# A change to a kernel

A Trainium2 kernel in raw Bass. Each change is traced through the code before it is run; then its result is given, and at the end why.

## The inputs

The reference program's inputs, by name, type and shape:

~~~text
L0_attn_inputs: float32 [8, 512, 256]
L0_attn_W_qkv: float32 [256, 4096]
L0_attn_W_out: float32 [2048, 256]
L0_ffn_alpha: float32 []
L0_ffn_w_gate: float32 [256, 8]
L0_ffn_b_gate: float32 [8]
L0_ffn_W1m: float32 [256, 1024]
L0_ffn_b1m: float32 [1024]
L0_ffn_W2m: float32 [1024, 256]
L0_ffn_b2m: float32 [256]
L0_ffn_W1e: float32 [8, 256, 1024]
L0_ffn_b1e: float32 [8, 1024]
L0_ffn_W2e: float32 [8, 1024, 256]
L0_ffn_b2e: float32 [8, 256]
L1_attn_W_write: float32 [256, 256]
L1_attn_W_read: float32 [256, 256]
L1_attn_decay: float32 [4]
L1_attn_log_alpha: float32 [4]
L1_ffn_g1: float32 [256]
L1_ffn_g2: float32 [256]
L1_ffn_wq: float32 [256, 256]
L1_ffn_wk: float32 [256, 64]
L1_ffn_wv: float32 [256, 64]
L1_ffn_wo: float32 [256, 256]
L1_ffn_gate: float32 [256, 4]
L1_ffn_w1: float32 [4, 256, 768]
L1_ffn_w2: float32 [4, 768, 256]
L1_ffn_w3: float32 [4, 256, 768]
~~~

## The kernel

This version passes the check below. Parts that the changes do not touch are left out, as marked.

~~~python
from contextlib import ExitStack
import concourse.bass as bass
import numpy as np
from concourse import mybir
F32 = mybir.dt.float32
F32R = mybir.dt.float32r
U32 = mybir.dt.uint32
ALU = mybir.AluOpType
ACT = mybir.ActivationFunctionType
AX = mybir.AxisListType
ds = bass.ds
P = 128
B, S, D = 8, 512, 256
KT = D // P
TT = S // P
T = B * S
EPS_LN = 1e-5
BIG = 1e30
KVH = 16
HD = 64
def hold(ctx, nc, spent=None):
    def sb(name, shape, dt=F32):
        return ctx.enter_context(nc.sbuf_tensor(name, shape, dt))
    def ps(name, shape=(P, 512)):
        return ctx.enter_context(nc.psum_tensor(name, list(shape), F32))
    def sem(name):
        held = ctx.enter_context(nc.semaphore(name))
        if spent is not None:
            spent.append(held)
        return held
# ... lines 31 to 38 left out
SLOTS = 3
NF = 1 + TOP
# ... lines 41 to 44 left out
        sb, ps, sem = hold(ctx, nc, spent)
# ... lines 46 to 57 left out
        at = sb("gt_at", [B, 8], U32)
# ... lines 59 to 71 left out
        cleared = sem("ln_cleared")
        turned = sem("ln_turned")
        high = sem("ln_high")
        low = sem("ln_low")
        loaded = sem("gt_loaded")
        chain = sem("gt_chain")
        exped = sem("gt_exped")
# ... lines 79 to 214 left out
        sb, ps, sem = hold(ctx, nc)
# ... lines 216 to 222 left out
        hidden = sb("nw_h", [P, SLOTS, S])
# ... lines 224 to 501 left out
def head_attention_phase(nc, w_heads, wo_heads, slopes, ident, xh, xl, acc, xh_dram, xl_dram, row_sb, coef_sb,
                         rows_dram, coef_dram, rows, coef, w1_all, w2_all, w1_early, w2_early, early_loaded, spent):
    with ExitStack() as ctx:
        sb, ps, sem = hold(ctx, nc, spent)
        rel = sb("at_rel", [P, S])
        slope_sb = sb("at_slope", [P, 2 * KVH])
        bias = sb("at_bias", [P, 2, S])
# ... lines 509 to 518 left out
        pT = [sb(f"at_pT{i}", [P, 2, TT, S]) for i in range(2)]
        nmax = sb("at_nmax", [P, 2 * TT])
# ... lines 521 to 534 left out
        consts = sem("at_consts")
# ... lines 536 to 545 left out
        exped = sem("at_exped")
# ... lines 547 to 560 left out
        def ahead(t, qt):
# ... lines 562 to 574 left out
        def _(sp):
# ... lines 576 to 593 left out
            row = sp.value_load(rows[0:1, 0:1], min_val=0, max_val=E0)
# ... lines 595 to 617 left out
        def _(pool):
# ... lines 619 to 621 left out
            pool.affine_select(out=rel[:], in_=rel[:], compare_op=ALU.is_ge, fill=BIG, base=S - P,
                               pattern=[[-1, S]], channel_multiplier=1).then_inc(consts, 1)
# ... lines 624 to 627 left out
            def scale(t, qt):
# ... lines 629 to 656 left out
        def _(act):
# ... lines 658 to 666 left out
            def exps(n, u):
                N = (u // 2 + 1) * P
                act.wait_ge(masked, n * 8 + (u + 3))
                act.activation(p_sb[:, u, 0:N], p_sb[:, u, 0:N], ACT.Exp, bias=nmax[:, u:u + 1],
                               scale=-1.0, accum_out=total[:, u:u + 1]).then_inc(exped, 1)
# ... lines 672 to 701 left out
        def _(dve):
# ... lines 703 to 729 left out
            def mask(n, u):
                N = (u // 2 + 1) * P
# ... lines 732 to 790 left out
        def _(pe):
# ... lines 792 to 829 left out
            def score(n, par, u, between=None, late=None):
                N = (u // 2 + 1) * P
                at = slice(u // 2 * P, u // 2 * P + P)
                pe.wait_ge(masked, n * 8 + (u + 2))
                for i, (q, k) in enumerate([(0, 0), (1, 0), (0, 1)]):
                    if i == 1 and between is not None:
                        between()
                    if i == 2 and late is not None:
                        turnable(*late)
                        if late[1] == 0:
                            turned_out(late[0] + (-1))
                    for h in range(2):
                        rows = slice(HD * h, HD * h + HD)
                        ins = pe.matmul(s_ps[h][:, 0:N], qst[par][rows, q, at], k_twice[par][rows, k, 0:N],
                                        start=(i == 0), stop=(i == 2))
                        if i == 2:
                            ins.then_inc(scored, 1)
            def turn(qt):
                for h in range(2):
                    for k in range(qt + 1):
                        for half in range(2):
                            rows = slice(HD * half, HD * half + HD)
# ... lines 852 to 913 left out
def recurrence_phase(nc, x1_dram, w_write, w_read, decay, log_alpha, ident, y, r1, s_dram):
    with ExitStack() as ctx:
        sb, ps, sem = hold(ctx, nc)
# ... lines 917 to 928 left out
        ahead = sb("rc_ahead", [P, S])
# ... lines 930 to 944 left out
        cleared = sem("rc_cleared")
# ... lines 946 to 966 left out
        def row(vector):
# ... lines 968 to 971 left out
        def _(sp):
            sp.dma_start(gam[:], row(decay)).then_inc(w_loaded, 16)
            sp.dma_start(la[:], row(log_alpha)).then_inc(w_loaded, 16)
# ... lines 975 to 994 left out
        def _(pool):
            pool.iota(ahead[:], [[1, S]], base=-1, channel_multiplier=-1,
                      allow_small_or_imprecise_dtypes=True).then_inc(pool_chain, 1)
            for h in range(RH):
                pool.wait_ge(act_chain, 3 + h)
                pool.affine_select(out=factor[:, h, :], in_=factor[:, h, :], compare_op=ALU.is_ge, fill=0.0,
                                   base=-1, pattern=[[1, S]], channel_multiplier=-1).then_inc(pool_chain, 1)
        @block.scalar
        def _(act):
            def roots(n):
                act.wait_ge(var_done, n * TT + TT)
                act.activation(std[:, 0, :], mv[:, :, 1], ACT.Sqrt, bias=eps[:, 0:1]).then_inc(std_done, 1)
            def rms(n):
                act.wait_ge(normed, n * TT + TT)
                for i in range(TT):
                    act.activation(squares[:, i, :], y[:, n * TT + i, :], ACT.Square,
                                   accum_out=sq_sum[:, i:i + 1]).then_inc(squared, 1)
# ... lines 1012 to 1014 left out
                act.activation(std[:, 1, :], sq_sum[:], ACT.Sqrt, scale=1.0 / D, bias=eps[:, 1:2]).then_inc(rms_done, 1)
            def take_turn(n, k):
                act.wait_ge(turned, KT * n + k + 1)
                act.activation(yT[n % 2][:, k, 1:S + 1], n_ps[k][:], ACT.Copy).then_inc(turn_out, 1)
            def take_values(n, half):
                act.wait_ge(valued, 2 * n + half + 1)
                act.activation(v[n % 2][:, 2 * half:2 * half + 2, :].rearrange("p i d -> p (i d)"), n_ps[half][:],
                               ACT.Copy).then_inc(value_out, 1)
            def take_read(n, g):
                act.wait_ge(read, 2 * n + g + 1)
                act.activation(readT[:, g, :], r_ps[g][:], ACT.Copy).then_inc(read_out, 1)
            act.wait_ge(w_loaded, 64)
            act.activation(gam[:], gam[:], ACT.Exp, scale=-1.0).then_inc(act_chain, 1)
# ... lines 1028 to 1033 left out
            act.wait_ge(cleared, 1)
# ... lines 1035 to 1054 left out
        def _(dve):
# ... lines 1056 to 1089 left out
            ins.then_inc(cleared, 1)
            dve.wait_ge(pool_chain, 1)
            dve.tensor_scalar(ahead[:], ahead[:], 0.0, None, ALU.max).then_inc(dve_chain, 1)
            dve.wait_ge(act_chain, 1)
            dve.tensor_scalar(gam[:], gam[:], 1.0, None, ALU.add).then_inc(dve_chain, 1)
# ... lines 1095 to 1126 left out
        def _(pe):
# ... lines 1128 to 1144 left out
            def dots(n, g, t):
# ... lines 1146 to 1148 left out
                for h in range(2):
                    rows = slice(HD * h, HD * h + HD)
                    pe.matmul(d_ps[t % 2][h][:, 0:WIDTHS[t]], yT[n % 2][rows, g, P * t:P * t + P],
                              yT[n % 2][rows, g, 1 + P * t:1 + S], start=True, stop=True).then_inc(dotted, 1)
            def reads(n, g, i):
# ... lines 1154 to 1158 left out
                for h in range(2):
                    head = 2 * g + h
# ... lines 1161 to 1212 left out
QH = 16
QD = D // QH
KV1 = 4
REP = QH // KV1
VP = 32
# ... lines 1218 to 1224 stand in the diff
QUARTER = P // 4
def q_features():
    m, block, half, h, r = np.ix_(range(2), range(2), range(2), range(4), range(QD // 2))
    return (m * P + block * 64 + h * QD + half * (QD // 2) + r).reshape(-1)
def rope_tables():
    inv = (1.0 / 10000.0 ** (np.arange(0, QD, 2, dtype=np.float32) / np.float32(QD))).astype(np.float32)
# ... lines 1231 to 1233 left out
    sin[:QD // 2] *= -1.0
    d = q_features()[0:P] % QD
# ... lines 1236 to 1249 left out
def attention_phase(nc, w_proj, w_out, g1, ropes, spreads, ident, y, r1, recip_dram):
    with ExitStack() as ctx:
        sb, ps, sem = hold(ctx, nc)
# ... lines 1253 to 1255 left out
        rope = sb("aa_rope", [P, 3, S])
        spread = sb("aa_spread", [P, 2, 4, P], F32R)
        hidden = sb("aa_hidden", [P, S])
        xrT = sb("aa_xrT", [P, KT, S])
# ... lines 1260 to 1272 stand in the diff
        shares = sb("aa_shares", [P, S])
        oT = sb("aa_oT", [P, 2, S])
        nmax = sb("aa_nmax", [P, 2, TT, REP])
# ... lines 1276 to 1283 stand in the diff
        m_ps = [ps(f"aa_m_ps{i}") for i in range(2)]
# ... lines 1285 to 1292 stand in the diff
        dve_out = sem("aa_dve_out")
        act_out = sem("aa_act_out")
        exchanged = [sem(f"aa_exchanged{m}") for m in range(2)]
        q_turned = sem("aa_q_turned")
        k_turned = sem("aa_k_turned")
        k_low = sem("aa_k_low")
        scored = sem("aa_scored")
        masked = sem("aa_masked")
        parted = sem("aa_parted")
# ... lines 1302 to 1307 stand in the diff
        totals_in = sem("aa_totals_in")
        inverted = sem("aa_inverted")
        recip_out = sem("aa_recip_out")
        shares_in = sem("aa_shares_in")
        normed = sem("aa_normed")
# ... lines 1313 to 1333 stand in the diff
        ORDER.extend((B - 1, name) for name in ("out0", "out1"))
        PLACE = {job: i for i, job in enumerate(ORDER)}
        BY_ACT = [name[0] in "Mkpqx" and name != "kk" for _, name in ORDER]
        def bank_of(n, name):
            return m_ps[PLACE[n, name] % 2]
        def made_by(n, name):
            return PLACE[n, name] + 1
        def out_by(i):
            return BY_ACT[0:i + 1].count(BY_ACT[i])
        def group_of(n, s):
            return n * KV1 + s // REP
        @block.sync
        def _(sp):
            for to, src in ((g1_sb, g1), (wp, w_proj.rearrange("(k p) n -> p k n", p=P))):
                sp.dma_start(to[:], src).then_inc(loaded, 16)
# ... lines 1349 to 1360 stand in the diff
                    to, of = QUARTER * block, QUARTER * (block ^ 1)
                    sp.dma_start(turn2[to:to + QUARTER, m, :], turn1[of:of + QUARTER, m, :]).then_inc(exchanged[m], 16)
            def place(G):
                n, g = divmod(G, KV1)
                sp.wait_ge(act_out, out_by(PLACE[n, f"M{g}"]))
                for h in range(REP):
                    at = 64 * (h % 2) + M_ROW
                    sp.dma_start(q_all[n % 2][at:at + 2, 2 * g + h // 2, :].bitcast(F32),
                                 minusT[2 * h:2 * h + 2, :]).then_inc(placed, 16)
            def pack(G):
                pair, low = G // 2, 64 * (G % 2)
                sp.wait_ge(o_out, G + 1)
                sp.dma_start(totals[:], o_sb[QD:P:VP, :].rearrange("h (j c) -> h j c", c=QD)).then_inc(totals_in, 16)
                if pair >= 2:
                    sp.wait_ge(normed, pair - 1)
                for h in range(REP):
                    at = low + QD * h
                    sp.dma_start(o_packed[pair % 2][at:at + QD, :], o_sb[VP * h:VP * h + QD, :]).then_inc(packed, 16)
            def spread_out(G):
                pair, low = G // 2, 64 * (G % 2)
                sp.wait_ge(inverted, G + 1)
                sp.dma_start(recip_dram[G % 2].rearrange("h (j c) -> (h j) c", c=QD), recip[:]).then_inc(recip_out, 16)
# ... lines 1383 to 1385 left out
                sp.dma_start(shares[low:low + 64, :], recip_dram[G % 2].rearrange("(h a) c -> h a c", a=1)
                             .broadcast_to([REP, QD, S])).then_inc(shares_in, 16)
# ... lines 1388 to 1393 left out
            for G in range(GROUPS):
                if G + 2 < GROUPS:
                    place(G + 2)
                n, g = divmod(G + 1, KV1)
                if g == 0 and n + 1 < B:
                    exchange(n + 1, 0)
                pack(G)
                if g == 0 and n + 1 < B:
                    exchange(n + 1, 1)
# ... lines 1403 to 1409 stand in the diff
            sp.wait_ge(shares_in, 16 * GROUPS)
# ... lines 1411 to 1431 stand in the diff
                pool.tensor_tensor(turn1[low, 2, :], turn1[low, 2, :], turn2[low, 2, :], ALU.add).then_inc(k_turned, 1)
# ... lines 1433 to 1450 stand in the diff
                pool.tensor_tensor(q_parts[low, m, 1, :], turn1[high, m, :], q_parts[high, m, 1, :].bitcast(F32), ALU.subtract)\
# ... lines 1452 to 1479 stand in the diff
            def take_x(n, k):
                act.wait_ge(made, made_by(n, f"x{k}"))
                act.activation(xrT[:, k, :], bank_of(n, f"x{k}")[:], ACT.Copy, scale=g1_sb[:, k:k + 1]).then_inc(act_out, 1)
            def take_raw(n, m):
                act.wait_ge(made, made_by(n, f"q{m}"))
                act.activation(turn1[:, m, :], bank_of(n, f"q{m}")[:], ACT.Copy).then_inc(act_out, 1)
            def take_minus(n, g):
                act.wait_ge(made, made_by(n, f"M{g}"))
                if n * KV1 + g > 0:
                    act.wait_ge(placed, 16 * REP * (n * KV1 + g))
                act.activation(minusT, bank_of(n, f"M{g}")[0:2 * REP, :], ACT.Copy).then_inc(act_out, 1)
            def take_o(G):
                act.wait_ge(weighed, G + 1)
                if G > 0:
                    act.wait_ge(packed, 16 * REP * G)
                    act.wait_ge(totals_in, 16 * G)
                act.activation(o_sb[:], o_ps[:], ACT.Copy).then_inc(o_out, 1)
            def take(job):
                if job and job[1][0] == "x":
                    take_x(job[0], int(job[1][1]))
                if job and job[1][0] == "q":
                    take_raw(job[0], int(job[1][1]))
                if job and job[1][0] == "M":
                    take_minus(job[0], int(job[1][1]))
                if job and job[1][0] == "k" and job[1] != "kk":
                    take_k(job[0], int(job[1][1]))
                if job and job[1][0] == "p":
# ... lines 1507 to 1513 stand in the diff
                    G = group_of(n, s)
                    exps(n, s, 0)
                    take(late)
                    exps(n, s, 1)
                    take(side_job(n, s, 0))
                    exps(n, s, 2)
                    late = side_job(n, s, 1)
                    if s % REP == 2 and G > 0:
# ... lines 1522 to 1524 left out
        def _(dve):
            low, high = slice(0, P // 2), slice(P // 2, P)
            def make_xr(n, i):
                if n > 0:
                    dve.wait_ge(q_turned, 14 * (n - 1) + 7 * (i // 2) + 7)
                dve.tensor_scalar(xr[:, i, :], y[:, n * TT + i, :], r1[:, n * TT + i:n * TT + i + 1], None, ALU.mult)\
                    .then_inc(xr_made, 1)
            def take_k(n):
                dve.wait_ge(made, made_by(n, "kk"))
                bank = bank_of(n, "kk")
                dve.tensor_tensor(turn1[low, 2, :], bank[low, :], rope[low, 2, :], ALU.mult)
                dve.tensor_tensor(turn2[low, 2, :], bank[high, :], rope[high, 2, :], ALU.mult).then_inc(dve_out, 1)
            def take_v(n):
                dve.wait_ge(made, made_by(n, "v"))
                dve.tensor_copy(v[n % 2][:, :, :, 0:QD], bank_of(n, "v")[:, 0:TT * KV1 * QD]
                                .rearrange("p (i g d) -> p i g d", g=KV1, d=QD)).then_inc(dve_out, 1)
            def low_k(n):
                dve.wait_ge(k_turned, 2 * n + 2)
                dve.tensor_tensor(kk[high, :], turn1[low, 2, :], kk[low, :].bitcast(F32), ALU.subtract).then_inc(k_low, 1)
            def take_out(n, half):
                dve.wait_ge(made, made_by(n, f"out{half}"))
# ... lines 1546 to 1556 stand in the diff
                if G > 0:
                    dve.wait_ge(made, made_by((G - 1) // KV1, f"M{(G - 1) % KV1}"))
                dve.tensor_scalar(minus[:, :, :, 0], nmax[:, G % 2], -1.0, None, ALU.mult).then_inc(parted, 1)
                dve.wait_ge(parted, 2 * G + 1)
                dve.scalar_tensor_tensor(out=minus[:, :, :, 1], in0=nmax[:, G % 2], scalar=-1.0,
# ... lines 1562 to 1568 left out
            def norm(pair):
                dve.wait_ge(packed, 32 * REP * (pair + 1))
                dve.wait_ge(shares_in, 32 * (pair + 1))
                if pair >= 2:
                    dve.wait_ge(made, made_by(pair // 2 - 1, "out1"))
                dve.tensor_tensor(oT[:, pair % 2, :], o_packed[pair % 2][:], shares[:], ALU.mult).then_inc(normed, 1)
            def take(job):
                if not job:
                    return
                n, name = job
                if name == "kk":
                    take_k(n)
                if name == "v":
                    take_v(n)
                if name[0:3] == "out":
                    take_out(n, int(name[3]))
            for i in range(TT):
                make_xr(0, i)
            for i in range(2):
# ... lines 1588 to 1607 stand in the diff
            for n in range(B):
                for s in range(STEPS1):
                    G, h = group_of(n, s), s % REP
# ... lines 1611 to 1617 stand in the diff
                        invert(G - 2)
# ... lines 1619 to 1631 stand in the diff
            take_out(B - 1, 0)
            take_out(B - 1, 1)
        @block.tensor
        def _(pe):
            def bank_free(n, name):
                i = PLACE[n, name] - 2
                if i >= 0:
                    pe.wait_ge(act_out if BY_ACT[i] else dve_out, out_by(i))
            def turn_x(n, k):
                pe.wait_ge(xr_made, n * TT + TT)
                bank_free(n, f"x{k}")
                for i in range(TT):
# ... lines 1644 to 1650 stand in the diff
                    ins = pe.matmul(bank_of(n, name)[:], wp[:, k, PROJ[name]:PROJ[name] + P], xrT[:, k, :],
                                    start=(k == 0), stop=(k == KT - 1))
                ins.then_inc(made, 1)
            def project_v(n):
                bank_free(n, "v")
                W = KV1 * QD
                for i in range(TT):
                    for k in range(KT):
                        ins = pe.matmul(bank_of(n, "v")[:, i * W:i * W + W], xrT[:, k, i * P:i * P + P],
                                        wp[:, k, PROJ["v"]:PROJ["v"] + W], start=(k == 0), stop=(k == KT - 1))
                ins.then_inc(made, 1)
            def spread_k(n, g):
                bank_free(n, f"k{g}")
                pe.wait_ge(k_low, n + 1)
                pe.matmul(bank_of(n, f"k{g}")[:], spread[:, 1, g, :], kk[:], start=True, stop=True).then_inc(made, 1)
            def spread_q(n, i):
                bank_free(n, f"p{i}")
                m, pair_of = divmod(i, 4)
                pe.wait_ge(q_turned, 14 * n + 7 * m + 7)
                pe.matmul(bank_of(n, f"p{i}")[:], spread[:, 0, pair_of, :], q_parts[:, m, pair_of // 2, :], start=True, stop=True)\
                    .then_inc(made, 1)
            def turn_minus(n, g):
                bank_free(n, f"M{g}")
                pe.wait_ge(parted, 2 * (n * KV1 + g) + 2)
                for i in range(TT):
                    ins = pe.transpose(bank_of(n, f"M{g}")[0:2 * REP, i * P:i * P + P],
                                       minus[:, i].rearrange("p h c -> p (h c)").bitcast(F32), ident[:])
                ins.then_inc(made, 1)
            def project_out(n, half):
                pe.wait_ge(normed, 2 * n + 2)
                bank_free(n, f"out{half}")
                for i in range(2):
                    at = (2 * half + i) * P
                    for pair in range(2):
                        ins = pe.matmul(bank_of(n, f"out{half}")[:, i * D:i * D + D], oT[:, pair, at:at + P], wo[:, pair, :],
                                        start=(pair == 0), stop=(pair == 1))
# ... lines 1687 to 1723 stand in the diff
                    ins = pe.matmul(o_ps[VP * h:VP * h + VP, k * P:S], v[n % 2][:, k, g, :],
                                    pT[G % 2][:, h, BLOCK_AT[k]:BLOCK_AT[k] + S - k * P], start=(k == 0), stop=(k == TT - 1))
                if k == TT - 1:
                    ins.then_inc(weighed, 1)
            def side(job):
                if not job:
                    return
                n, name = job
                if name[0] == "x":
                    turn_x(n, int(name[1]))
                if name == "kk" or name[0] == "q":
                    project(n, name)
                if name == "v":
                    project_v(n)
                if name[0] == "k" and name != "kk":
                    spread_k(n, int(name[1]))
                if name[0] == "p":
                    spread_q(n, int(name[1]))
                if name[0] == "M":
                    turn_minus(n, int(name[1]))
                if name[0:3] == "out":
                    project_out(n, int(name[3]))
            turn_x(0, 0)
            turn_x(0, 1)
            pe.wait_ge(loaded, 32)
            for name in ("kk", "q0"):
                side((0, name))
# ... lines 1751 to 1780 stand in the diff
                        weigh(G - 1, 2)
# ... lines 1782 to 1793 stand in the diff
                project_out(B - 1, half)
E1 = 4
H1 = 3 * D
M1 = H1 // P
RING1 = 3
CH = 2
NT = B * TT
TILES = (CH * T + E1 * (S - 1)) // S
# ... lines 1802 to 1824 left out
        at = t * TT + i
        pool.indirect_dma_start(xg[:, i, :], None, rows_dram, bass.IndirectOffsetOnAxis(places[:, at:at + 1], 0))\
            .then_inc(got, 16)
def routing_phase(nc, g2, gate, tables, ident, y, w1, w3, w2, w13_raw, w2_raw, w_loaded, owner, places, shares, xg, got,
# ... lines 1829 to 1831 left out
    with ExitStack() as ctx:
        sb, ps, sem = hold(ctx, nc)
# ... lines 1834 to 1851 left out
        late = sb("rt_late", [1, TILES, E1 - 1])
# ... lines 1853 to 1857 left out
        part = sb("rt_part", [P, 2, CH, NT])
# ... lines 1859 to 1878 left out
        exped = sem("rt_exped")
# ... lines 1880 to 1925 left out
        def _(act):
            def root(b):
# ... lines 1928 to 1931 left out
                act.activation(rms[:], sq_sum[:], ACT.Sqrt, scale=1.0 / D, bias=eps[:, 0:1]).then_inc(rooted, 1)
# ... lines 1933 to 1938 left out
            act.activation(prob[:], prob[:], ACT.Exp).then_inc(exped, 1)
        @block.vector
        def _(dve):
# ... lines 1942 to 1963 left out
            count = [1]
            def link(ins):
                count[0] += 1
                ins.then_inc(chain, 1)
                dve.wait_ge(chain, count[0])
# ... lines 1969 to 1977 left out
            dve.wait_ge(exped, 1)
# ... lines 1979 to 2092 left out
def expert_phase(nc, w1, w3, w2, g2, w13_raw, w2_raw, w_loaded, ident, y, owner, places, shares, xg, got, rows_dram,
                 acc_dram, x1_dram, s_dram, out_dram):
    with ExitStack() as ctx:
        sb, ps, sem = hold(ctx, nc)
# ... lines 2097 to 2101 left out
        hid = sb("ex_hid", [P, RING1, S])
        hh, hl = (sb(f"ex_h{x}", [P, RING1, S], F32R) for x in "hl")
        o_sb = [sb(f"ex_o{i}", [P, TT, D]) for i in range(2)]
        a_ps = [ps(f"ex_a_ps{i}") for i in range(2)]
        b_ps = [ps(f"ex_b_ps{i}") for i in range(2)]
# ... lines 2107 to 2187 left out
        def _(act):
# ... lines 2189 to 2200 left out
            def take_out(t):
# ... lines 2202 to 2204 left out
                for i in range(2):
                    act.activation(o_sb[t % 2][:, i, :], o_ps[0][:, i * D:i * D + D], ACT.Copy,
                                   scale=shares[:, t * TT + i:t * TT + i + 1]).then_inc(taken_a, 1)
# ... lines 2208 to 2328 left out
def recurrent_kernel(nc, x, w_heads, wo_heads, slopes, w_gate, b_gate, alpha, w1_all, w2_all, b1_all, b2_all, w_write,
# ... lines 2330 to 2339 left out
    with ExitStack() as whole:
        sb, _, _ = hold(whole, nc)
        ident = sb("ident", [P, P])
        spent = []
        with ExitStack() as layer0:
            sb, _, _ = hold(layer0, nc)
            xsum = sb("xsum", [P, KT, B])
            rows = sb("rows", [1, B * NF], U32)
# ... lines 2348 to 2436 left out
~~~

## The check

Each version is built for the chip and then run in the instruction-level simulator with its race detector on. The run must end, and the outputs must be finite and agree with the reference within bounds. A version can fail by a data race, a semaphore race, a deadlock, NaN or inf, wrong values, a read of memory that it has not written, or a refusal by the build. The simulator fills memory that was never written with NaN and refuses most reads of bytes that still belong to an earlier tile.

## Change 1, to the kernel above

~~~diff
--- before.py
+++ after.py
@@ -1218,7 +1218,9 @@
 STEPS1 = KV1 * REP
 PIECES = 3
 WIDTH = 2 * S + S // 2
-BLOCK_AT = [0, S + P, 2 * S, S]
+PART_AT = [0, S, S + 3 * P]
+PART_COLS = [S, 3 * P, 3 * P]
+BLOCK_AT = [0, S, S + 3 * P, S + 5 * P]
 M_ROW = 3 * QD
 PROJ = {"q0": 0, "q1": P, "kk": 2 * P, "v": 3 * P}
 PROJ_COLS = 3 * P + KV1 * QD
@@ -1260,13 +1262,12 @@
         turn1 = sb("aa_turn1", [P, 3, S])
         turn2 = sb("aa_turn2", [P, 3, S])
         xr = turn2[:, 0:2, :].rearrange("p a (i d) -> p (a i) d", d=D)
-        ones = turn1[P // 2:P // 2 + QD, 2, :]
         minusT = turn2[P // 2:P // 2 + 2 * REP, 2, :]
         q_parts = sb("aa_q_parts", [P, 2, 2, S], F32R)
         kk = sb("aa_kk", [P, S], F32R)
         v = [sb(f"aa_v{i}", [P, TT, KV1, VP]) for i in range(2)]
         q_all = [sb(f"aa_q{i}", [P, QH // 2, S], F32R) for i in range(2)]
-        k_all = [sb(f"aa_k{i}", [P, 2, KV1, S], F32R) for i in range(2)]
+        k_all = [sb(f"aa_k{i}", [P, KV1, S], F32R) for i in range(2)]
         pT = [sb(f"aa_pT{i}", [P, REP, WIDTH]) for i in range(2)]
         o_sb = sb("aa_o", [P, S])
         o_packed = [sb(f"aa_o_packed{i}", [P, S]) for i in range(2)]
@@ -1276,8 +1277,7 @@
         minus = sb("aa_minus", [P, TT, REP, 2], F32R)
         totals = sb("aa_totals", [P, QD])
         recip = sb("aa_recip", [P, QD])
-        late = sb("aa_late", [P, P], F32R)
-        twice = sb("aa_twice", [P, 2, P], F32R)
+        one_rows = sb("aa_one_rows", [P, 2])
         a_ps = [ps(f"aa_a_ps{i}") for i in range(2)]
         b_ps = [ps(f"aa_b_ps{i}") for i in range(3)]
         o_ps = ps("aa_o_ps")
@@ -1285,8 +1285,6 @@
         loaded = sem("aa_loaded")
         tables_loaded = sem("aa_tables_loaded")
         consts = sem("aa_consts")
-        cleared = sem("aa_cleared")
-        ones_placed = sem("aa_ones_placed")
         set_up = sem("aa_set_up")
         xr_made = sem("aa_xr_made")
         made = sem("aa_made")
@@ -1302,6 +1300,7 @@
         placed = sem("aa_placed")
         pieced = sem("aa_pieced")
         exped = sem("aa_exped")
+        hid = sem("aa_hid")
         weighed = sem("aa_weighed")
         o_out = sem("aa_o_out")
         packed = sem("aa_packed")
@@ -1313,21 +1312,24 @@
         block = ctx.enter_context(nc.Block())
         GROUPS = B * KV1
         FIRST = ["x0", "x1", "kk", "q0", "k0", "p0", "p1", "v", "q1", "k1", "p2", "p3", "M0", "k2", "k3", "p4", "p5", "p6", "p7"]
-        NEXT = {(0, 0): "x0", (0, 1): "x1", (1, 1): "q0", (2, 0): "kk", (2, 1): "q1", (3, 1): "v", (4, 0): "k0",
-                (6, 1): "p0", (7, 1): "p1", (8, 1): "p2", (9, 1): "k1", (10, 0): "p3", (11, 0): "k2", (12, 0): "p4",
+        NEXT = {(0, 1): "q0", (1, 1): "kk", (2, 0): "q1", (3, 1): "v", (4, 1): "k0",
+                (6, 1): "p0", (7, 0): "p1", (8, 1): "p2", (9, 1): "k1", (10, 0): "p3", (11, 0): "k2", (12, 0): "p4",
                 (12, 1): "k3", (13, 0): "M0", (13, 1): "p5", (14, 0): "p6", (15, 0): "p7"}
         SAME = {(1, 0): "M1", (5, 0): "M2", (9, 0): "M3"}
-        BEFORE = {(7, 0): "out0", (8, 0): "out1"}
+        AFTER_NEXT = {(14, 1): "x0", (15, 1): "x1"}
+        BEFORE = {(7, 1): "out0", (8, 0): "out1"}
         def side_job(n, s, slot):
             at = (s, slot)
             if at in SAME:
                 return n, SAME[at]
             if at in NEXT and n + 1 < B:
                 return n + 1, NEXT[at]
+            if at in AFTER_NEXT and n + 2 < B:
+                return n + 2, AFTER_NEXT[at]
             if at in BEFORE and n > 0:
                 return n - 1, BEFORE[at]
             return None
-        ORDER = [(0, name) for name in FIRST]
+        ORDER = [(0, name) for name in FIRST] + [(1, "x0"), (1, "x1")]
         for n in range(B):
             for s in range(STEPS1):
                 ORDER.extend(job for job in (side_job(n, s, 0), side_job(n, s, 1)) if job)
@@ -1349,12 +1351,6 @@
             sp.dma_start(rope[:], ropes).then_inc(tables_loaded, 16)
             sp.dma_start(pT[1][:].rearrange("p h c -> p (h c)")[:, 0:2 * S], spreads.rearrange("p a b c -> p (a b c)")).then_inc(tables_loaded, 16)
             sp.dma_start(wo[:], w_out).then_inc(tables_loaded, 16)
-            sp.wait_ge(consts, 4)
-            for i in range(2):
-                for e in range(2):
-                    at = 64 * e + M_ROW
-                    for g in range(KV1):
-                        sp.dma_start(k_all[i][at:at + QD, e, g, :].bitcast(F32), ones).then_inc(ones_placed, 16)
             def exchange(n, m):
                 sp.wait_ge(act_out, out_by(PLACE[n, f"q{m}"]))
                 for block in range(4):
@@ -1403,7 +1399,6 @@
                 spread_out(G)
             sp.wait_ge(loaded, 32)
             sp.wait_ge(tables_loaded, 48)
-            sp.wait_ge(ones_placed, 16 * 4 * KV1)
             sp.wait_ge(placed, 16 * REP * GROUPS)
             sp.wait_ge(totals_in, 16 * GROUPS)
             sp.wait_ge(packed, 16 * REP * GROUPS)
@@ -1411,21 +1406,25 @@
         @block.gpsimd
         def _(pool):
             pool.memset(hidden[:], 0.0).then_inc(consts, 1)
-            pool.wait_ge(consts, 1)
-            pool.memset(ones, 0.0).then_inc(consts, 1)
+            pool.memset(one_rows[:], 1.0).then_inc(consts, 1)
             pool.wait_ge(consts, 2)
-            pool.memset(pT[0][:, :, 0:S], 0.0).then_inc(cleared, 1)
             pool.affine_select(out=hidden[:], in_=hidden[:], compare_op=ALU.is_ge, fill=BIG, base=S - P,
                                pattern=[[-1, S]], channel_multiplier=1).then_inc(consts, 1)
-            pool.wait_ge(consts, 3)
-            pool.memset(ones[0:2, :], 1.0).then_inc(consts, 1)
+            pool.affine_select(out=one_rows[:], in_=one_rows[:], compare_op=ALU.is_ge, fill=0.0, base=-M_ROW,
+                               pattern=[[-64, 2]], channel_multiplier=1).then_inc(consts, 1)
             pool.wait_ge(consts, 4)
-            for i in range(2):
-                for e in range(2):
-                    pool.wait_ge(cleared, 2 * i + e + 1)
-                    other = slice(64 - 64 * e, P - 64 * e)
-                    pool.tensor_copy(k_all[i][other, e, :, :], pT[0][other, :, 0:S]).then_inc(cleared, 1)
-            pool.wait_ge(cleared, 5)
+            pool.affine_select(out=one_rows[:], in_=one_rows[:], compare_op=ALU.is_ge, fill=0.0, base=M_ROW + 1,
+                               pattern=[[64, 2]], channel_multiplier=-1).then_inc(consts, 1)
+            pool.wait_ge(consts, 5)
+            pool.tensor_tensor(one_rows[:, 0:1], one_rows[:, 0:1], one_rows[:, 1:2], ALU.add).then_inc(consts, 1)
+            def hide(n, s):
+                G, h = group_of(n, s), s % REP
+                wide = pT[G % 2][:, h, 0:2 * S].rearrange("p (a c) -> p a c", a=2)[:, :, 0:P]
+                narrow = pT[G % 2][:, h, WIDTH - S:WIDTH].rearrange("p (a c) -> p a c", a=2)[:, :, P:2 * P]
+                for late, last in ((wide, 2), (narrow, 3)):
+                    pool.wait_ge(exped, (n * STEPS1 + s) * PIECES + last)
+                    pool.affine_select(out=late, in_=late, compare_op=ALU.is_ge, fill=0.0, base=0,
+                                       pattern=[[0, 2], [1, P]], channel_multiplier=-1).then_inc(hid, 1)
             def turn_k(n):
                 pool.wait_ge(dve_out, out_by(PLACE[n, "kk"]))
                 low = slice(0, P // 2)
@@ -1433,18 +1432,23 @@
                 pool.wait_ge(k_turned, 2 * n + 1)
                 pool.tensor_scalar(kk[low, :], turn1[low, 2, :], 1.0, 1.0, ALU.mult, ALU.mult).then_inc(k_turned, 1)
                 pool.wait_ge(k_turned, 2 * n + 2)
-            def turn_q(n, m):
+            def turn_q(n, m, part):
                 count = 14 * n + 7 * m
                 low, high = slice(0, P // 2), slice(P // 2, P)
-                pool.wait_ge(exchanged[m], 64 * (n + 1))
-                pool.tensor_tensor(turn1[:, m, :], turn1[:, m, :], rope[:, 0, :], ALU.mult).then_inc(q_turned, 1)
-                pool.tensor_tensor(turn2[:, m, :], turn2[:, m, :], rope[:, 1, :], ALU.mult).then_inc(q_turned, 1)
-                pool.wait_ge(q_turned, count + 2)
-                pool.tensor_tensor(turn1[:, m, :], turn1[:, m, :], turn2[:, m, :], ALU.add).then_inc(q_turned, 1)
-                pool.wait_ge(q_turned, count + 3)
-                pool.tensor_scalar(q_parts[low, m, 0, :], turn1[low, m, :], 1.0, 1.0, ALU.mult, ALU.mult).then_inc(q_turned, 1)
-                pool.tensor_scalar(q_parts[high, m, 1, :], turn1[high, m, :], 1.0, 1.0, ALU.mult, ALU.mult).then_inc(q_turned, 1)
-                pool.wait_ge(q_turned, count + 5)
+                if part == 0:
+                    pool.wait_ge(exchanged[m], 64 * (n + 1))
+                    pool.tensor_tensor(turn1[:, m, :], turn1[:, m, :], rope[:, 0, :], ALU.mult).then_inc(q_turned, 1)
+                    pool.tensor_tensor(turn2[:, m, :], turn2[:, m, :], rope[:, 1, :], ALU.mult).then_inc(q_turned, 1)
+                    return
+                if part == 1:
+                    pool.wait_ge(q_turned, count + 2)
+                    pool.tensor_tensor(turn1[:, m, :], turn1[:, m, :], turn2[:, m, :], ALU.add).then_inc(q_turned, 1)
+                    pool.wait_ge(q_turned, count + 3)
+                    pool.tensor_scalar(q_parts[low, m, 0, :], turn1[low, m, :], 1.0, 1.0, ALU.mult, ALU.mult).then_inc(q_turned, 1)
+                    pool.tensor_scalar(q_parts[high, m, 1, :], turn1[high, m, :], 1.0, 1.0, ALU.mult, ALU.mult)\
+                        .then_inc(q_turned, 1)
+                    pool.wait_ge(q_turned, count + 5)
+                    return
                 pool.tensor_tensor(q_parts[high, m, 0, :], turn1[low, m, :], q_parts[low, m, 0, :].bitcast(F32), ALU.subtract)\
                     .then_inc(q_turned, 1)
                 pool.wait_ge(q_turned, count + 6)
@@ -1452,28 +1456,35 @@
                     .then_inc(q_turned, 1)
                 pool.wait_ge(q_turned, count + 7)
             turn_k(0)
-            turn_q(0, 0)
-            turn_q(0, 1)
-            for n in range(1, B):
-                turn_k(n)
-                turn_q(n, 0)
-                turn_q(n, 1)
+            for m in range(2):
+                for part in range(3):
+                    turn_q(0, m, part)
+            for n in range(B):
+                for s in range(STEPS1):
+                    hide(n, s)
+                    if n + 1 < B:
+                        if s in (2, 5, 8):
+                            pool.wait_ge(hid, 2 * (n * STEPS1 + s + 1))
+                        if s == 2:
+                            turn_k(n + 1)
+                        if s in (3, 4, 5):
+                            turn_q(n + 1, 0, s - 3)
+                        if s in (6, 7, 8):
+                            turn_q(n + 1, 1, s - 6)
         @block.scalar
         def _(act):
             def exps(n, s, piece):
                 done = (n * STEPS1 + s) * PIECES + piece
-                N = S if piece < 2 else S // 2
+                at, N = PART_AT[piece], PART_COLS[piece]
                 if s % REP == 0 and piece == 0 and group_of(n, s) >= 2:
                     act.wait_ge(weighed, group_of(n, s) - 1)
                 act.wait_ge(pieced, done + 1)
-                act.activation(pT[group_of(n, s) % 2][:, s % REP, piece * S:piece * S + N], b_ps[done % 3][:, 0:N], ACT.Exp, scale=-1.0)\
+                act.activation(pT[group_of(n, s) % 2][:, s % REP, at:at + N], b_ps[done % 3][:, 0:N], ACT.Exp, scale=-1.0)\
                     .then_inc(exped, 1)
             def take_k(n, g):
                 act.wait_ge(made, made_by(n, f"k{g}"))
-                for e in range(2):
-                    row = slice(64 * e, 64 * e + M_ROW)
-                    ins = act.activation(k_all[n % 2][row, e, g, :], bank_of(n, f"k{g}")[row, :], ACT.Copy)
-                ins.then_inc(act_out, 1)
+                act.activation(k_all[n % 2][:, g, :], bank_of(n, f"k{g}")[:], ACT.Identity, bias=one_rows[:, 0:1])\
+                    .then_inc(act_out, 1)
             def take_q(n, i):
                 act.wait_ge(made, made_by(n, f"p{i}"))
                 act.activation(q_all[n % 2][:, i, :], bank_of(n, f"p{i}")[:], ACT.Copy).then_inc(act_out, 1)
@@ -1507,7 +1518,11 @@
                     take_q(job[0], int(job[1][1]))
             act.wait_ge(loaded, 32)
             for name in FIRST:
+                if name == "k0":
+                    act.wait_ge(consts, 6)
                 take((0, name))
+            take((1, "x0"))
+            take((1, "x1"))
             late = None
             for n in range(B):
                 for s in range(STEPS1):
@@ -1546,11 +1561,12 @@
                 at = y[:, n * TT + 2 * half:n * TT + 2 * half + 2, :].rearrange("p i d -> p (i d)")
                 dve.tensor_tensor(at, bank_of(n, f"out{half}")[:], at, ALU.add).then_inc(dve_out, 1)
             def mask(G, h, i):
-                done = (G * REP + h) * TT + i
+                done = (G * REP + h) * TT + TT - 1 - i
                 N = (i + 1) * P
+                head = h ^ 1
                 dve.wait_ge(scored, done + 1)
-                dve.tensor_tensor_reduce(out=a_ps[i % 2][:, 0:N], in0=a_ps[i % 2][:, 0:N], in1=hidden[:, S - N:S], scale=1.0,
-                                         scalar=BIG, op0=ALU.add, op1=ALU.min, accum_out=nmax[:, G % 2, i, h:h + 1])\
+                dve.tensor_tensor_reduce(out=a_ps[done % 2][:, 0:N], in0=a_ps[done % 2][:, 0:N], in1=hidden[:, S - N:S], scale=1.0,
+                                         scalar=BIG, op0=ALU.add, op1=ALU.min, accum_out=nmax[:, G % 2, i, head:head + 1])\
                     .then_inc(masked, 1)
             def part(G):
                 dve.wait_ge(masked, (G + 1) * REP * TT)
@@ -1588,20 +1604,17 @@
                 dve.memset(v[i][:], 1.0)
             dve.wait_ge(tables_loaded, 48)
             dve.tensor_copy(spread[:].rearrange("p a b c -> p (a b c)"), pT[1][:].rearrange("p h c -> p (h c)")[:, 0:2 * S]).then_inc(set_up, 1)
-            for i in range(2):
-                dve.tensor_copy(twice[:, i, :], ident[:]).then_inc(set_up, 1)
             take_k(0)
             low_k(0)
-            dve.wait_ge(consts, 4)
-            dve.tensor_copy(late[:], hidden[:, S - P:S]).then_inc(set_up, 1)
+            dve.wait_ge(consts, 3)
             for h in range(REP):
-                for i in range(TT):
+                for i in (3, 2, 1, 0):
                     mask(0, h, i)
                 if h == 0:
                     take((0, "v"))
             part(0)
             for h in range(REP):
-                for i in range(TT):
+                for i in (3, 2, 1, 0):
                     mask(1, h, i)
             for i in range(TT):
                 make_xr(1, i)
@@ -1611,7 +1624,7 @@
                     if h == 0 and G + 1 < GROUPS:
                         part(G + 1)
                     if G + 2 < GROUPS:
-                        for i in range(2):
+                        for i in (3, 2):
                             mask(G + 2, h, i)
                     take(side_job(n, s, 0))
                     if h == 0 and G > 1:
@@ -1619,13 +1632,13 @@
                     if h == 2 and G > 2 and G % 2 == 1:
                         norm((G - 3) // 2)
                     if G + 2 < GROUPS:
-                        for i in range(2, TT):
+                        for i in (1, 0):
                             mask(G + 2, h, i)
                     take(side_job(n, s, 1))
                     if s == 3 and n + 1 < B:
                         low_k(n + 1)
-                    if s in (9, 10, 14, 15) and n + 2 < B:
-                        make_xr(n + 2, (9, 10, 14, 15).index(s))
+                    if s in (9, 10, 12, 13) and n + 2 < B:
+                        make_xr(n + 2, (9, 10, 12, 13).index(s))
             invert(GROUPS - 2)
             invert(GROUPS - 1)
             norm(GROUPS // 2 - 1)
@@ -1644,7 +1657,7 @@
                     ins = pe.transpose(bank_of(n, f"x{k}")[:, P * i:P * i + P], xr[:, i, P * k:P * k + P], ident[:])
                 ins.then_inc(made, 1)
             def project(n, name):
-                if name == "kk":
+                if name == ("q0" if n > 0 else "kk"):
                     pe.wait_ge(act_out, out_by(PLACE[n, "x1"]))
                 bank_free(n, name)
                 for k in range(KT):
@@ -1687,37 +1700,38 @@
                 ins.then_inc(made, 1)
             def score(G, h, i):
                 n, g = divmod(G, KV1)
-                head = g * REP + h
+                rows = slice(64 - 64 * (h % 2), P - 64 * (h % 2))
+                pair = 2 * g + h // 2
                 N = (i + 1) * P
-                done = (G * REP + h) * TT + i
-                if h == 0 and i == 0:
+                done = (G * REP + h) * TT + TT - 1 - i
+                if h == 0 and i == 3:
                     pe.wait_ge(act_out, out_by(max(PLACE[n, f"k{g}"], PLACE[n, f"p{2 * g}"])))
-                if h == 2 and i == 0:
+                if h == 2 and i == 3:
                     pe.wait_ge(act_out, out_by(PLACE[n, f"p{2 * g + 1}"]))
                 if done >= 2:
                     pe.wait_ge(masked, done - 1)
-                pe.matmul(a_ps[i % 2][:, 0:N], q_all[n % 2][:, head // 2, N - P:N], k_all[n % 2][:, head % 2, g, 0:N],
+                pe.matmul(a_ps[done % 2][:, 0:N], q_all[n % 2][rows, pair, N - P:N], k_all[n % 2][rows, g, 0:N],
                           start=True, stop=True).then_inc(scored, 1)
-            def piece(n, s, part):
+            def piece(n, s, k):
                 G, h = group_of(n, s), s % REP
                 g, par = G % KV1, n % 2
-                head = g * REP + h
+                rows = slice(64 * (h % 2), 64 * (h % 2) + 64)
+                pair = 2 * g + h // 2
+                part = min(k, 2)
                 done = (n * STEPS1 + s) * PIECES + part
-                if h == 0 and part == 0:
+                if h == 0 and k == 0:
                     pe.wait_ge(placed, 16 * REP * (G + 1))
-                if done >= 3:
+                if done >= 3 and k < 3:
                     pe.wait_ge(exped, done - 2)
-                blocks = (((0, 0),), ((1, P), (3, 0)), ((2, 0),))[part]
-                for k, at in blocks:
-                    pe.matmul(b_ps[done % 3][:, at:at + S - k * P], k_all[par][:, head % 2, g, k * P:k * P + P],
-                              q_all[par][:, head // 2, k * P:S], start=(k < 3), stop=False)
-                N = len(blocks) * P
-                pe.matmul(b_ps[done % 3][:, 0:N], late[:], twice[:].rearrange("p a q -> p (a q)")[:, 0:N],
-                          start=False, stop=True).then_inc(pieced, 1)
+                at, N = BLOCK_AT[k] - PART_AT[part], S - k * P
+                ins = pe.matmul(b_ps[done % 3][:, at:at + N], k_all[par][rows, g, k * P:k * P + P],
+                                q_all[par][rows, pair, k * P:S], start=(k < 3), stop=(k != 2))
+                if k != 2:
+                    ins.then_inc(pieced, 1)
             def weigh(G, k):
                 n, g = divmod(G, KV1)
                 if k == 0:
-                    pe.wait_ge(exped, REP * PIECES * (G + 1))
+                    pe.wait_ge(hid, 2 * REP * (G + 1))
                     if G > 0:
                         pe.wait_ge(o_out, G)
                 for h in range(REP):
@@ -1751,30 +1765,29 @@
             pe.wait_ge(set_up, 1)
             for name in ("k0", "p0", "p1"):
                 side((0, name))
-            pe.wait_ge(cleared, 5)
-            pe.wait_ge(ones_placed, 16 * 4 * KV1)
             for h in range(REP):
-                for i in range(TT):
+                for i in (3, 2, 1, 0):
                     score(0, h, i)
                 for name in (("v",), ("q1",), ("k1",), ("p2", "p3", "M0"))[h]:
                     side((0, name))
             for h in range(REP):
-                for i in range(TT):
+                for i in (3, 2, 1, 0):
                     score(1, h, i)
                 for name in (("k2",), ("k3", "p4"), ("p5",), ("p6", "p7"))[h]:
                     side((0, name))
-            pe.wait_ge(set_up, 4)
+            side((1, "x0"))
+            side((1, "x1"))
             for n in range(B):
                 for s in range(STEPS1):
                     G, h = group_of(n, s), s % REP
                     ahead = G + 2 < GROUPS
                     piece(n, s, 0)
                     if ahead:
-                        score(G + 2, h, 0)
-                    side(side_job(n, s, 0))
+                        score(G + 2, h, 3)
                     piece(n, s, 1)
                     if ahead:
-                        score(G + 2, h, 1)
+                        score(G + 2, h, 2)
+                    side(side_job(n, s, 0))
                     if h == 1 and G > 0:
                         weigh(G - 1, 1)
                     if h == 2 and G > 0:
@@ -1782,12 +1795,13 @@
                         weigh(G - 1, 3)
                     piece(n, s, 2)
                     if ahead:
-                        score(G + 2, h, 2)
+                        score(G + 2, h, 1)
+                    piece(n, s, 3)
+                    if ahead:
+                        score(G + 2, h, 0)
                     side(side_job(n, s, 1))
                     if h == 0 and G > 0:
                         weigh(G - 1, 0)
-                    if ahead:
-                        score(G + 2, h, 3)
             for k in range(TT):
                 weigh(GROUPS - 1, k)
             for half in range(2):
~~~

### Trace

1. Hunks in order.
- Constants: `BLOCK_AT` becomes [0,512,896,1152]; `PART_AT` is [0,512,896]; `PART_COLS` is [512,384,384].
- Buffers: `ones`, `late`, `twice` and one half of `k_all` go; `one_rows` [128,2] comes.
- Semaphores: `cleared` and `ones_placed` go; `hid` comes.
- Job tables: x0/x1 are made two batches ahead.
- SP: the ones DMAs and their final wait go.
- Pool: `one_rows`, `hide` and a `turn_q` cut in three.
- ACT: `exps` addresses, `take_k` by Identity with a bias, two x jobs.
- DVE: masks run i=3..0 on `done % 2` for head h^1; xr steps move to 12 and 13.
- PE: 64-row scores and pieces, four piece calls, and `weigh` waits on `hid`.

2. Layout of pT. The blocks are 512, 384, 256 and 128 columns wide, at 0, 512, 896 and 1152, ending at 1280 = `WIDTH`. Part 2 holds blocks 2 and 3: offsets 896-896=0 with N=256, and 1152-896=256 with N=128. `exps` reads 384 columns of that bank, all written.

3. Does the split group keep its bits? k=2 has start=True, stop=False; k=3 has start=False. The Trainium skill's PSUM page says `first_mm` clears the bits of the whole bank, and a later matmul overwrites where the bit is clear. Columns 256..383 are therefore overwritten. Only `score(G + 2, h, 1)` stands between them, in an `a_ps` bank. `pieced` rises for k=0, 1, 3, three per step, as `done + 1` expects.

4. `hide`. `wide` takes columns 0..127 and 512..639. `narrow` starts from 768 with pitch 256 and offset 128: 896..1023 and 1152..1279. These are the four diagonals. The condition is col - p >= 0, so a query at or after the key stays. The waits are exped 3j+2 (parts 0 and 1) and 3j+3. While `wide` is rewritten, ACT can write only 896..1279. `weigh` waits for 8(G+1), which is two for each of the group's four steps. Overwriting pT[G%2] waits for `weighed` G-1, which follows `hid`.

5. Can the unmasked exponential become inf before selection? Above the diagonal the exponent is score minus a maximum over visible keys only; it can be positive, and inf needs about 88. The input scales are left out. The select replaces such elements with 0.0, so only a check on intermediates would see it. This stays a small risk.

6. `one_rows`. The first select keeps p >= 48+64j, the second p <= 49+64j. Column 0 is 1 at 48, 49; column 1 at 112, 113; the sum has all four. Waits 2, 4 and 5 separate the links. ACT waits for `consts` 6 before k0. DVE needs `hidden`: the third increment belongs to its select, issued before the `one_rows` select on the same queue, which the skill calls strict FIFO. The bias is a legal [128,1] operand.

7. Rows 50..63 and 114..127 of k_all were once zero and now come from the bank of `spread[:, 1, g, :]`. The construction of the table is left out. q rows 48, 49 must already be zero before `place` for the old scores, so the q table has empty rows there; the k table's are not shown. If its rows 48, 49, 112 or 113 were nonzero, values would be wrong. No printed line suggests it.

8. Contraction. Piece h uses rows 64(h%2), pair 2g+h//2: the former `head // 2` and `head % 2`. Score h uses the other half, head h^1, and the mask writes `head = h ^ 1`. The pair is the same, so the waits at h=0 and h=2 cover it.

9. Row tiles. Do two row tiles write one bank together? A score is in `a_ps` and a piece in `b_ps`. Step h to h+1 changes tile on the same a bank, but `masked >= done-1` comes between; on the b bank, `exped >= done-2`. k=3 has the same tile as k=2.

10. Score numbering: done for i=3,2,1,0 is 4j..4j+3, banks 0,1,0,1, in both engines. At done=6, masked>=5 means mask 4 has read bank 0. DVE takes slot 0 after masks 3, 2, while PE issues side 0 after scores 3, 2 and before score 1. No cycle arises.

11. Job order. Prologue FIRST then (1,x0),(1,x1); PE, ACT and `ORDER` agree. A middle batch: q0(0,1), M1(1,0), kk(1,1), q1(2,0), v(3,1), k0(4,1), M2(5,0), p0(6,1), p1(7,0), out0(7,1), out1(8,0), p2(8,1), k1, p3, M3 among them at (9,0). Correction: at step 9, slot 0 is M3 and slot 1 is k1. No slot is used twice, and x0(14,1), x1(15,1) are free. Two places back for each is drained earlier: out0 waits for p0, taken at step 7 after exps 0; p2 for out0, taken by DVE at step 7; k1 for p2, taken late in step 9 after exps(9,0), which needs only piece 0; x1 for x0, taken at step 15 after exps 0.

12. xrT. x0 of n+2 is made at step 14, after v of n+1 at step 3 in PE order, so ACT overwrites it after its readers. q0, first for n>0, waits for x1. `kk` and v follow it.

13. xr lives in turn2[:,0:2]. `make_xr(n+2, i)` at 9, 10, 12, 13 waits for q_turned 14(n+1)+7 or +14, reached by Pool at steps 5 and 8. PE needs all four at 14. The exchange of n+2 waits for q0's act_out, after x1's transposes. `take_raw` writing turn1 follows q0, x0, `xr_made` and so the last Pool read. q_parts is rewritten after q0 of the next batch, which PE made after p7.

14. Pool cycle. Step 2: `turn_k(n+1)` needs DVE's kk of step 1. `low_k` at DVE step 3 needs it; Pool's `hide(n,2)` needs only exps of step 2. PE k0 at (4,1) follows. Step 3 waits for exchange 0 after `hide(n,3)`; step 6 for exchange 1, whose SP predecessor `pack(4n-1)` needs take_o at step 2. p0 at (6,1) needs part 2 of step 5. `weigh` at step 4 needs hide(3), issued before the wait. For n=0 the SP lines 1388 to 1393 are left out, but q0 and q1 come no later than before.

15. Split turn_q: after part 0, Pool runs a hide, then waits for count+2; the sequence 2, 3, 5, 6, 7 is intact, and each cross-half read follows a wait. kk[low] is overwritten after dve_out of kk, made after k3's read in PE order.

16. Output side: norm(2n-1) at step 6 precedes out0 at (7,1); norm(2n) at step 14 waits for out1 of n-1, at (8,0). The last batches: x jobs stop at n+2=8, with x of 7 made in n=5.

17. Weighing: no fault is found. The riskiest new access is Pool's in-place select on pT between ACT's write and PE's read, closed by `pool.wait_ge(exped, ...)` and `pe.wait_ge(hid, 2 * REP * (G + 1))`. Remaining doubt lies in the unseen k spread rows and in the size of unmasked exponents. The forecast is a pass.

Verdict before the run: it passes the check (chance of passing: 82 in 100).

### Result

The version produced NaN or inf.

~~~text
NonfiniteError: dt.float32@aa_b_ps0_set:[[512, 128], [1, 512]]_acted has 3 nonfinite elements, 0.00457763671875%
~~~

## Trying a fix

Step 5 found this: the message's 3 nonfinite elements in the `[512, 128], [1, 512]` Exp output read from `aa_b_ps0` are likely unmasked exponents above 88. A repair must bound them before `act.activation`; diagonal blocks of all three parts need it.

~~~diff
--- before.py
+++ after.py
@@ -1302,4 +1302,5 @@
         exped = sem("aa_exped")
         hid = sem("aa_hid")
+        bounded = sem("aa_bounded")
         weighed = sem("aa_weighed")
         o_out = sem("aa_o_out")
@@ -1479,5 +1480,5 @@
                 if s % REP == 0 and piece == 0 and group_of(n, s) >= 2:
                     act.wait_ge(weighed, group_of(n, s) - 1)
-                act.wait_ge(pieced, done + 1)
+                act.wait_ge(bounded, done + 1)
                 act.activation(pT[group_of(n, s) % 2][:, s % REP, at:at + N], b_ps[done % 3][:, 0:N], ACT.Exp, scale=-1.0)\
                     .then_inc(exped, 1)
@@ -1561,4 +1562,9 @@
                 at = y[:, n * TT + 2 * half:n * TT + 2 * half + 2, :].rearrange("p i d -> p (i d)")
                 dve.tensor_tensor(at, bank_of(n, f"out{half}")[:], at, ALU.add).then_inc(dve_out, 1)
+            def bound(n, s, piece):
+                done = (n * STEPS1 + s) * PIECES + piece
+                N = P if piece < 2 else PART_COLS[piece]
+                dve.wait_ge(pieced, done + 1)
+                dve.tensor_scalar(b_ps[done % 3][:, 0:N], b_ps[done % 3][:, 0:N], -80.0, None, ALU.max).then_inc(bounded, 1)
             def mask(G, h, i):
                 done = (G * REP + h) * TT + TT - 1 - i
@@ -1624,7 +1630,9 @@
                     if h == 0 and G + 1 < GROUPS:
                         part(G + 1)
+                    bound(n, s, 0)
                     if G + 2 < GROUPS:
                         for i in (3, 2):
                             mask(G + 2, h, i)
+                    bound(n, s, 1)
                     take(side_job(n, s, 0))
                     if h == 0 and G > 1:
@@ -1632,4 +1640,5 @@
                     if h == 2 and G > 2 and G % 2 == 1:
                         norm((G - 3) // 2)
+                    bound(n, s, 2)
                     if G + 2 < GROUPS:
                         for i in (1, 0):
~~~

With `ALU.max` at -80.0 and `scale=-1.0`, no diagonal exponent exceeds 80, so Exp stays finite. Visible exponents are at most about 0 and do not change; `hide` still zeroes the late ones. DVE now stands between PE and ACT. Each `bound` follows the PE order, and `score(G + 2, h, 1)` needs only mask 3, so no cycle appears. The main risk is a deadlock through the left-out waits of `invert`, or a second fault hidden so far. Chance of passing: 84 in 100.

The patched version passed the check.

The pass confirms that bounding the exponents before Exp removes the nonfinite elements, and that the left-out waits bring no deadlock; the patched version was not run on a chip. The patch cures the fault that the check reports, an inf written before the select, and keeps the late select; since the select replaces the hidden values either way, the final outputs of a chip would likely be the same without it. It gives up the direct step from PE to ACT and adds three DVE operations per step. "Each `bound` follows the PE order" is false: `bound(n, s, 1)` follows mask 2, but `piece(n, s, 1)` precedes score 2.

## Why change 1 failed

A value that a later select discards must still be finite when Exp writes it. That follows from the check, which wants no inf, and from the order of Exp before Pool's `affine_select(... fill=0.0 ...)`.

Before the change, the matmul of `late` and `twice` added `BIG = 1e30` to the hidden keys before Exp.

On a chip, `weigh` waits for `hid`, so the select's zeros should replace the inf before use. Likely only the checker objects.

The trace in hindsight. Step 5 reached the place and weighed it wrongly. It wrote that "inf needs about 88" and that "only a check on intermediates would see it", then set this aside as "a small risk". The assumption was that hidden scores stay close to the visible maximum; no printed line bounds them.

The printed code argued the other way. `mask` takes its minimum after adding `hidden`, so query 0 is referred to key 0 alone, while Exp meets all 127 later keys of its diagonal block. The removed protection should have ranked first, since finiteness is part of the check.

Step 17 then named Pool's select between ACT and PE as the riskiest access. That order holds, but it concerns who writes when, and not the value Exp writes. Its "no fault is found" and its forecast of a pass were false. The doubt of steps 7 and 17 about the k table's spare rows is not the fault: the patched version keeps the same `take_k`, with its bias, and passes.

To carry over. When a causal mask moves from before an exponential to after it while the subtracted maximum still covers visible keys only, bound the hidden scores against that maximum, or mask them, before the exponential: a later fill of 0.0 does not stop the exponential from overflowing on the way.
